# A change to a kernel

A Trainium2 kernel in raw Bass. Each change is traced through the code before it is run; then its result is given, and at the end why.

## The inputs

The reference program's inputs, by name, type and shape:

~~~text
x: float32 [625, 768]
src: int32 [10625]
dst: int32 [10625]
edge_type_3: int32 [10625]
edge_type_34: int32 [10625]
node_type_3: int32 [625]
L0_gnn_W_rel: float32 [34, 768, 768]
L0_gnn_W_root: float32 [768, 768]
L0_gnn_b_rgcn: float32 [768]
L0_gnn_W_gcn: float32 [768, 768]
L0_gnn_b_gcn: float32 [768]
L1_gnn_W1: float32 [768, 768]
L1_gnn_b1: float32 [768]
L1_gnn_W2: float32 [768, 768]
L1_gnn_b2: float32 [768]
L2_gnn_node_emb: float32 [3, 128]
L2_gnn_w_rel1: float32 [3, 896, 896]
L2_gnn_w_root1: float32 [896, 896]
L2_gnn_b1: float32 [896]
L2_gnn_w_rel2: float32 [3, 896, 768]
L2_gnn_w_root2: float32 [896, 768]
L2_gnn_b2: float32 [768]
L2_gnn_w_rel3: float32 [3, 768, 768]
L2_gnn_w_root3: float32 [768, 768]
L2_gnn_b3: float32 [768]
L3_gnn_W: float32 [768, 768]
L3_gnn_b: float32 [768]
~~~

## The kernel

This version passes the check below. Parts that the changes do not touch are left out, as marked.

~~~python
from collections import namedtuple
from contextlib import ExitStack
import concourse.bass as bass
from concourse import mybir
ALU = mybir.AluOpType
ACT = mybir.ActivationFunctionType
AX_X = mybir.AxisListType.X
F32 = mybir.dt.float32
F32R = mybir.dt.float32r
F16 = mybir.dt.float16
I32 = mybir.dt.int32
U16 = mybir.dt.uint16
N = 625
NT = 5
NP = N // NT
NPC = NP + 1
NC = NT * NPC
BANK = 512
PART = (NC // 4 * 2 + 2, NC - NC // 4 * 2 - 2)
LEFT = BANK - PART[0]
TILES_LEFT = BANK - 3 * NPC
NODES_LEFT = BANK - 3 * NP
E = 10625
EP = 125
EC = E // EP
SLOT = 128
LOT = 6
UNIT = 3
UNIT_COLS = UNIT * SLOT
EPS = 1e-5
def column(n_tile):
    return n_tile * NPC
def slots_of(keys, lot):
    return (E // (lot * SLOT) + keys + 1) * lot
def semaphores(nc, tag, ctx):
    made = []
    def clear():
        nc.clear_and_free_semaphores(made)
        nc.all_engine_barrier()
    ctx.callback(clear)
    def sem(name):
        made.append(nc.alloc_semaphore(f"{tag}_{name}"))
        return made[-1]
    return sem
def sort_edges(nc, tag, src, dst, etype, keys, lot, slot_src, slot_dst, lots, tile_of, first, aside):
    slots = slots_of(keys, lot)
    chunk = 17
    assert EC % chunk == 0 and slots <= BANK // 2
    with ExitStack() as ctx:
        def sb(name, shape, dt):
            return ctx.enter_context(nc.sbuf_tensor(f"{tag}_{name}", shape, dt))
# ... lines 52 to 62 left out
        before = sb("before", [EP, keys], F32)
# ... lines 64 to 82 left out
        ps_cnt = ctx.enter_context(nc.psum_tensor(f"{tag}_ps_cnt", [EP, 2, BANK // 2], F32))
        ps_slot = ctx.enter_context(nc.psum_tensor(f"{tag}_ps_slot", [SLOT, 2, BANK // 2], F32))
# ... lines 85 to 95 left out
        def _(sp):
            for i, a in enumerate((src, dst, etype)):
                sp.dma_start(raw[:, i, :], a.rearrange("(p c) -> p c", p=EP)).then_inc(loaded, 16)
# ... lines 99 to 115 left out
            def then(ins):
                chain[0] += 1
                ins.then_inc(step, 1)
                dve.wait_ge(step, chain[0])
# ... lines 120 to 160 left out
                def over_slots(row):
                    return row[:, at].unsqueeze(1).broadcast_to([EP, SLOT, chunk])
# ... lines 163 to 176 left out
        def _(pe):
# ... lines 178 to 182 left out
            for n in range(EC // chunk):
                aside_steps[1 + n](pe)
                pe.wait_ge(chunk_ready, n + 1)
                for c in range(chunk):
                    for i in range(2):
                        last = nc.tensor.matmul(ps_slot[:, i, 0:slots], at_slot[:, n % 2, i, :, c], is_tile[:, n % 2, c, :],
                                                start=(n == 0 and c == 0 and i == 0),
                                                stop=(n == EC // chunk - 1 and c == chunk - 1), skip_group_check=True)
                last.then_inc(chunk_used, 1)
            pe.wait_ge(chunk_used, EC // chunk)
            nc.tensor.nop().then_inc(done, 1)
def newton_rsqrt(v, then, out, d, tmp):
    then(v.tensor_tensor(tmp, out, out, ALU.mult))
    then(v.tensor_tensor(tmp, tmp, d, ALU.mult))
    then(v.tensor_scalar(tmp, tmp, -0.5, 1.5, ALU.mult, ALU.add))
    then(v.tensor_tensor(out, out, tmp, ALU.mult))
def row_statistics(v, stats, x, k):
    half = x.shape[2] // 2
    for i in range(2):
        last = v.bn_stats(stats[:, k, i, :], x[:, k, i * half:(i + 1) * half])
    return last
def row_scales(v, then, dve, inverted, rooted, count, moments, stats, var, rstd, tmp, tiles):
    at = slice(tiles[0], tiles[-1] + 1)
    for d in tiles:
        last = v.bn_aggr(moments[:, d, :], stats[:, d])
    then(last)
    then(v.tensor_scalar(var[:, at], moments[:, at, 1], EPS, None, ALU.add))
    v.reciprocal(rstd[:, at], var[:, at]).then_inc(inverted, 1)
    dve.wait_ge(rooted, count)
    newton_rsqrt(v, then, rstd[:, at], var[:, at], tmp[:, at])
def normalise_rows(nc, ctx, block, sem, x_dram, x, h, ident, spare_rows):
    width = x.shape[2]
    def sb(name, shape, dt):
        return ctx.enter_context(nc.sbuf_tensor(f"normal_{name}", shape, dt))
# ... lines 217 to 232 left out
    def _(sp):
        rows = x_dram.rearrange("(k p) f -> p k f", p=NP)
        for part in (slice(0, 112), slice(112, NP)):
            sp.dma_start(x[part], rows[part]).then_inc(x_loaded, 16)
        sp.wait_ge(spare_ready, 1)
        sp.dma_start(spare_rows.rearrange("(t p) f -> p t f", p=SLOT),
                     spare[:].unsqueeze(1).broadcast_to([SLOT, UNIT, width])).then_inc(spare_stored, 16)
        sp.wait_ge(spare_stored, 16)
    @block.gpsimd
    def _(pool):
        nc.gpsimd.memset(ident[:], 0.0).then_inc(ident_cleared, 1)
        pool.wait_ge(ident_cleared, 1)
        nc.gpsimd.affine_select(out=ident[:], in_=ident[:], compare_op=ALU.not_equal, fill=1.0, base=0,
                                pattern=[[-1, 128]], channel_multiplier=1).then_inc(ident_ready, 1)
        nc.gpsimd.memset(spare[:], 0.0).then_inc(spare_ready, 1)
    @block.scalar
    def _(act):
        nc.scalar.preload_act_table(ACT.Sqrt)
        act.wait_ge(inverted, 1)
        nc.scalar.activation(rstd[:], rstd[:], ACT.Sqrt).then_inc(rooted, 1)
# ... lines 253 to 255 left out
        def then(ins):
            chain[0] += 1
            ins.then_inc(step, 1)
            dve.wait_ge(step, chain[0])
# ... lines 260 to 271 left out
def load_rows(nc, block, sem, source, h, parts, dinv, adj_all, a, ones_f, ones):
# ... lines 273 to 281 left out
    def _(sp):
        for k in range(NT):
            sp.dma_start(h[:, k, 0:width], source[k * NP:(k + 1) * NP, :]).then_inc(loaded[k], 16)
    @block.gpsimd
    def _(pool):
        nc.gpsimd.memset(ones_f[:], 1.0).then_inc(ones_ready, 1)
        pool.wait_ge(ones_ready, 1)
        nc.gpsimd.tensor_copy(ones[:], ones_f[:]).then_inc(ones_ready, 1)
    @block.scalar
    def _(act):
        nc.scalar.preload_act_table(ACT.Sqrt)
        nc.scalar.copy(a[:], adj_all[:])
        for k in range(NT):
            act.wait_ge(rows_ready, k + 1)
            nc.scalar.copy(h_hi[:, k, 0:width], h[:, k, 0:width]).then_inc(hi_ready, 1)
        nc.scalar.copy(h_hi[:, :, width:wide], h[:, :, width:wide]).then_inc(hi_ready, 1)
    @block.vector
    def _(dve):
        v = nc.vector
        def scale(k):
            dve.wait_ge(loaded[k], 16)
            v.tensor_scalar(h[:, k, 0:width], h[:, k, 0:width], dinv[:, k:k + 1], None, ALU.mult).then_inc(rows_ready, 1)
        scale(0)
        for k in range(NT):
            if k < NT - 1:
                scale(k + 1)
            dve.wait_ge(hi_ready, k + 1)
            v.tensor_tensor(h_lo[:, k, 0:width], h[:, k, 0:width], h_hi[:, k, 0:width].bitcast(F32),
# ... lines 310 to 314 left out
RING = 3
def layer_buffers(nc, tag, ctx, width, out_width, mean):
    fc = width // 128
    made = {}
    def sb(name, shape, dt):
        made[name] = ctx.enter_context(nc.sbuf_tensor(f"{tag}_{name}", shape, dt))
# ... lines 321 to 337 left out
    made["ps_g"] = ctx.enter_context(nc.psum_tensor(f"{tag}_ps_g", [128, 2, 2 * BANK], F32))
    made["ps_o"] = ctx.enter_context(nc.psum_tensor(f"{tag}_ps_o", [128, 2, 2, BANK], F32))
    return made
def root_rows(nc, ctx, block, sem, normal, h, bias, w_root, ident, store_first, store_to):
    rows_normal, ident_ready = normal
    width = w_root.shape[0]
    fc = width // 128
    half = width // 2
    def sb(name, shape, dt):
        return ctx.enter_context(nc.sbuf_tensor(f"root_{name}", shape, dt))
# ... lines 348 to 358 left out
    ps_g = ctx.enter_context(nc.psum_tensor("root_ps_g", [128, 2 * BANK], F32))
    ps_o = ctx.enter_context(nc.psum_tensor("root_ps_o", [128, 2, 2, BANK], F32))
# ... lines 361 to 375 left out
    def nodes(cols):
        return cols.rearrange("p (k c) -> p k c", c=NP)
# ... lines 378 to 408 left out
    def _(act):
        nc.scalar.preload_act_table(ACT.Copy)
        act.wait_ge(bias_loaded, 16)
        nc.scalar.copy(bias_hi[:], bias_row[:]).then_inc(bias_hi_ready, 1)
# ... lines 413 to 427 left out
    def turn(pe, chunks):
        for f in chunks:
            if f:
                pe.wait_ge(g_raw_ready, f)
            else:
                pe.wait_ge(rows_normal, 1)
                pe.wait_ge(ident_ready, 1)
            for d in range(NT):
                at = NODES_LEFT + d * NP
                mm = t.transpose(ps_g[:, at:at + NP], h[:, d, f * 128:(f + 1) * 128], ident[0:NP, 0:NP])
            mm.then_inc(turned, 1)
    def products(pe, d):
# ... lines 440 to 444 left out
        for a in range(2):
# ... lines 446 to 449 left out
            for f in range(fc):
                if d == 0 and a == 0:
                    pe.wait_ge(g_ready, f + 1)
                    pe.wait_ge(w_ready, f + 1)
                for g, w in ((g_hi, w_hi), (g_hi, w_lo), (g_lo, w_hi)):
                    mm = t.matmul(out, g[:, f, d, 0:NP], w[:, f, cols], start=False, stop=(f == fc - 1 and g is g_lo))
        mm.then_inc(o_summed, 1)
    def step(*tiles, chunks=()):
        def run(pe):
            turn(pe, chunks)
            for d in tiles:
                products(pe, d)
        return run
    return step(chunks=range(2)), step(0, 1, chunks=range(2, fc)), step(2), step(3), step(4), step()
GROUPS = ((0, 1, 2), (3, 4))
LAG = 1
def layer(nc, block, sem, buffers, index, before, tag, h, parts, a, width, out_width, bias, w_rel, relations,
          adj=None, w_root=None, adj_all=None, dinv=None, relu=False, x=None, norm=False, next_scale=None,
          keep_rows=False, ident=None, store_to=None):
    mean = adj is not None
    fc = width // 128
    half = out_width // 2
    steps = relations + (w_root is not None)
    ring = RING
    h_hi, h_lo = parts
# ... lines 475 to 480 left out
    rows_split_before, weights_split_before, weights_before = before
    into_x = x is not None and not relu
    assert store_to is None or (into_x and steps == 1)
    def named(name, used=True):
        return sem(f"{tag}_{name}") if used else None
# ... lines 486 to 497 left out
    o_taken = named("o_taken")
    result_stored = named("result_stored", store_to is not None)
    inverted = named("inverted", norm)
    rooted = named("rooted", norm)
# ... lines 502 to 504 left out
    rows_split = named("rows_split", norm or relu)
    root = w_root is not None
    per = fc + 1 if mean else fc
    def sums_before(r):
        return (fc if root else 0) + r * per
    def step_of(r):
        return r + root
    def all_nodes(cols):
        return cols.rearrange("p (k c) -> p k c", c=NPC)[:, :, 0:NP]
    @block.sync
    def _(sp):
        def load_w(w, s):
            for f in range(fc):
                if f >= ring:
                    sp.wait_ge(w_ready, s * fc + f - ring + 1)
                elif not (isinstance(s, int) and s == 0):
                    sp.wait_ge(w_ready, s * fc - (fc - 1 - last_in(f)))
                sp.dma_start(w_raw[:, f % ring, :], w(f)).then_inc(w_loaded[f % ring], 16)
        def last_in(place):
            return max(f for f in range(fc) if f % ring == place)
        if weights_split_before is not None:
            sp.wait_ge(weights_split_before, weights_before)
        sp.dma_start(bias_rows, bias.unsqueeze(0).broadcast_to([NP, out_width])).then_inc(bias_loaded, 16)
        if root:
            load_w(lambda f: w_root[f * 128:(f + 1) * 128, :], 0)
        if mean:
            with sp.Fori(0, relations) as r:
                sp.wait_ge(a_ready, r + 1)
                sp.dma_start(a_raw[:], adj[bass.ds(r * NT, NT), :, :].rearrange("k p c -> p k c")).then_inc(a_loaded, 16)
                load_w(lambda f: w_rel[bass.ds(r, 1), f * 128:(f + 1) * 128, :].rearrange("a f o -> f (a o)"), step_of(r))
        elif relations:
            load_w(lambda f: w_rel[f * 128:(f + 1) * 128, :], 0)
        if store_to is not None:
            for d in range(NT):
                sp.wait_ge(o_taken, d + 1)
# ... lines 540 to 542 left out
    def _(act):
        def weights(s, f, uses):
            act.wait_ge(w_loaded[f % ring], 16 * (s * uses + f // ring + 1))
            if f == 0 and not (isinstance(s, int) and s == 0):
                act.wait_ge(o_summed, s * NT)
            nc.scalar.copy(w_hi[:, f, :], w_raw[:, f % ring, :]).then_inc(w_hi_ready, 1)
        def chunk(s, f, to, source, uses, which, k):
            weights(s, f, uses)
            act.wait_ge(which, k)
            nc.scalar.copy(to, source).then_inc(g_hi_ready, 1)
        def uses_of(f):
            return len([g for g in range(fc) if g % ring == f % ring])
# ... lines 555 to 570 left out
        elif relations:
            for f in range(fc):
                chunk(0, f, g_hi[:, f, :], ps_g[:, f % 2, LEFT:LEFT + NC], uses_of(f), g_summed, f + 1)
        if mean and adj_all is not None:
            act.wait_ge(g_summed, sums_before(relations))
            nc.scalar.copy(a[:], adj_all[:])
        if norm:
            for i, group in enumerate(GROUPS):
# ... lines 579 to 581 left out
                for d in group:
                    act.wait_ge(rows_ready, d + 1)
                    nc.scalar.activation(h_hi[:, d, 0:out_width], h[:, d, 0:out_width], ACT.Relu).then_inc(hi_ready, 1)
        elif x is None and relu:
            for d in range(NT):
                act.wait_ge(rows_ready, d + 1)
                nc.scalar.copy(h_hi[:, d, 0:out_width], h[:, d, 0:out_width]).then_inc(hi_ready, 1)
    @block.vector
    def _(dve):
        v = nc.vector
        chain = [0]
        def then(ins):
            chain[0] += 1
            ins.then_inc(step, 1)
            dve.wait_ge(step, chain[0])
        def w_low(s, f):
            dve.wait_ge(w_hi_ready, s * fc + f + 1)
            v.tensor_tensor(w_lo[:, f, :], w_raw[:, f % ring, :], w_hi[:, f, :].bitcast(F32),
                            ALU.subtract).then_inc(w_ready, 1)
        def g_low(s, f, source, only=lambda cols: cols):
            dve.wait_ge(g_hi_ready, s * fc + f + 1)
            v.tensor_tensor(only(g_lo[:, f, :]), only(source), only(g_hi[:, f, :].bitcast(F32)),
                            ALU.subtract).then_inc(g_ready, 1)
        def take(s, first, last):
            for d in range(NT):
                dve.wait_ge(o_summed, s * NT + d + 1)
                ps = ps_o[0:NP, d % 2, :, 0:half]
                to = (x if into_x else h)[:, d, 0:out_width].rearrange("p (a o) -> p a o", a=2)
                by = dinv[:, d:d + 1] if dinv is not None else 1.0
                base = bias_rows.rearrange("p (a o) -> p a o", a=2) if first and not into_x else to
                v.scalar_tensor_tensor(to, ps, by, base, ALU.mult, ALU.add).then_inc(o_taken, 1)
                if last:
                    dve.wait_ge(o_taken, s * NT + d + 1)
                    finish(d)
        def finish(d):
            rows = h[:, d, 0:out_width]
            if x is None:
                if relu:
                    v.tensor_scalar(rows, rows, 0.0, 1.0 if next_scale is None else next_scale[:, d:d + 1],
                                    ALU.max, ALU.mult).then_inc(rows_ready, 1)
                    dve.wait_ge(hi_ready, d + 1)
# ... lines 623 to 637 left out
        def normalise_group(i, group):
            at = slice(group[0], group[-1] + 1)
            row_scales(v, then, dve, inverted, rooted, i + 1, moments, stats, var, rstd, tmp, group)
            if next_scale is not None:
                then(v.tensor_tensor(rstd[:, at], rstd[:, at], next_scale[:, at], ALU.mult))
            for d in group:
                ins = v.tensor_scalar(h[:, d, 0:out_width], x[:, d, :], moments[:, d, 0:1], rstd[:, d:d + 1],
                                      ALU.subtract, ALU.mult)
                if not keep_rows:
                    ins.then_inc(rows_ready, 1)
            if keep_rows:
# ... lines 649 to 652 left out
        def lower_parts(group):
            for d in group:
                dve.wait_ge(hi_ready, d + 1)
                v.scalar_tensor_tensor(h_lo[:, d, 0:out_width], h[:, d, 0:out_width], 0.0,
                                       h_hi[:, d, 0:out_width].bitcast(F32), ALU.max, ALU.subtract).then_inc(rows_split, 1)
# ... lines 658 to 700 left out
    def _(pe):
        t = nc.tensor
        def products(s):
            for d in range(NT):
                if d >= 2:
                    pe.wait_ge(o_taken, s * NT + d - 1)
                elif not (isinstance(s, int) and s == 0):
                    pe.wait_ge(o_taken, s * NT)
                for a_half in range(2):
                    cols = slice(a_half * half, (a_half + 1) * half)
                    for f in range(fc):
                        if d == 0 and a_half == 0:
                            pe.wait_ge(g_ready, s * fc + f + 1)
                            pe.wait_ge(w_ready, s * fc + f + 1)
# ... lines 715 to 720 left out
        def wait_rows(k):
            pe.wait_ge(rows_split_before, k + 1)
        def over_edges(r, first):
            for f in range(fc):
# ... lines 725 to 729 left out
                for k in range(NT):
                    if not mean and f == 0:
                        wait_rows(k)
                    for part, rows in enumerate((h_hi, h_lo)):
                        for p in range(2):
                            at, cols = (LEFT, slice(0, PART[0])) if p == 0 else (BANK, slice(PART[0], NC))
                            mm = t.matmul(ps_g[:, buf, at:at + PART[p]], rows[:, k, f * 128:(f + 1) * 128],
                                          a[:, k, cols], start=(k == 0 and part == 0),
                                          stop=(k == NT - 1 and part == 1))
                mm.then_inc(g_summed, 1)
        if root:
# ... lines 741 to 766 left out
TWO = 2 * SLOT
def plan_units(nc, tag, dst, types, tile_of, lots, slot_src, slot_dst, units, src_index, row_index, row_inv, targets,
               plan, dinv):
    u_max = units
    with ExitStack() as ctx:
        def sb(name, shape, dt):
            return ctx.enter_context(nc.sbuf_tensor(f"{tag}_{name}", shape, dt))
# ... lines 774 to 791 left out
        rank = sb("rank", [u_max, N], F32)
        third = sb("third", [u_max, 1], F32)
        type_cnt = sb("type_cnt", [u_max, N], F32)
        rank_t = sb("rank_t", [NP, NT, u_max], F32)
# ... lines 796 to 820 left out
        ps_cnt = ctx.enter_context(nc.psum_tensor(f"{tag}_ps_cnt", [u_max, 2, BANK], F32))
        ps_t = ctx.enter_context(nc.psum_tensor(f"{tag}_ps_t", [NP, 2, BANK], F32))
        per_bank = BANK // cols
        ps_row = ctx.enter_context(nc.psum_tensor(f"{tag}_ps_row", [SLOT, 2, BANK], F32))
        ps_x = ctx.enter_context(nc.psum_tensor(f"{tag}_ps_x", [128, 2, 256], F32))
# ... lines 826 to 850 left out
        def _(sp):
            sp.dma_start(dst_i[:], dst.rearrange("(p c) -> p c", p=EP)).then_inc(loaded, 16)
            sp.wait_ge(lists_copied, 1)
            flat = targets.rearrange("u (t s) -> (u t) s", s=SLOT)
            sp.dma_start(flat[0:128, :], list_rows[:, 0, :]).then_inc(stored, 16)
            sp.dma_start(flat[128:UNIT * u_max, :], list_rows[0:UNIT * u_max - 128, 1, :]).then_inc(stored, 16)
            sp.wait_ge(stored, 32)
        @block.gpsimd
        def _(pool):
            def iota(to, pattern, channel=0, base=0):
                nc.gpsimd.iota(to, pattern, base=base, channel_multiplier=channel,
                               allow_small_or_imprecise_dtypes=True).then_inc(consts_ready, 1)
# ... lines 863 to 875 left out
        def _(act):
            nc.scalar.preload_act_table(ACT.Sqrt)
            act.wait_ge(inverted, 1)
            nc.scalar.activation(dinv[:], dinv[:], ACT.Sqrt).then_inc(rooted, 1)
        @block.vector
        def _(dve):
            chain = [0]
            def then(ins):
                chain[0] += 1
                ins.then_inc(step, 1)
                dve.wait_ge(step, chain[0])
# ... lines 887 to 915 left out
            then(v.tensor_tensor_scan(rank[:], present[:], zeros[:].broadcast_to([u_max, N]), 0.0, ALU.add, ALU.add))
            then(v.tensor_scalar(third[:], rank[:, N - 1:N], float(TWO), None, ALU.is_gt))
            then(v.tensor_scalar(rank[:], rank[:], -1.0 - (4 * SLOT - 1), None, ALU.add))
            then(v.tensor_tensor(rank[:], rank[:], present[:], ALU.mult))
# ... lines 920 to 947 left out
                def over_tiles(a):
                    return a[:, k, :].unsqueeze(2).broadcast_to([NP, u_max, UNIT])
# ... lines 950 to 964 left out
            then(v.tensor_scalar(row_cnt[:], row_cnt[:], 1.0, None, ALU.max))
            v.reciprocal(row_inv[:].rearrange("p (u t) -> p u t", t=UNIT), row_cnt[:])
            then(v.tensor_scalar(empty[:], row_dst[:], 0.0, None, ALU.is_lt))
            then(v.tensor_tensor(row_f[:], empty[:], spare[:].unsqueeze(1).broadcast_to([SLOT, u_max, UNIT]), ALU.mult))
# ... lines 969 to 977 left out
        def _(pe):
# ... lines 979 to 999 left out
            for k in range(NT):
                for i, a in enumerate((rank, type_cnt)):
                    t.transpose(ps_t[:, i, k * u_max:(k + 1) * u_max], a[:, k * NP:(k + 1) * NP], ident[0:u_max, 0:u_max])
            t.transpose(ps_x[0:1, 1, 0:u_max], third[:], ident[0:u_max, 0:u_max]).then_inc(turned, 1)
            for k in range(NT):
                pe.wait_ge(rows_ready, k + 1)
                for u in range(u_max):
                    at = u % per_bank * cols
                    mm = t.matmul(ps_row[:, u // per_bank, at:at + cols], is_slot[:, k % 2, :, u],
                                  load[:, k % 2, u].rearrange("p a t -> p (a t)"), start=(k == 0 and u % per_bank == 0),
                                  stop=(k == NT - 1 and u in (per_bank - 1, u_max - 1)), skip_group_check=True)
                mm.then_inc(rows_used, 1)
            pe.wait_ge(rows_used, NT)
# ... lines 1013 to 1017 left out
HALF = NC // 2
ONEHOTS = 8
COLUMNS = 5
Background = namedtuple("Background", "src dst etype kinds adj adj_all ident h node_types emb")
def add_means(nc, tag, units, w_rel, rows, sums, plan, src_index, slot_dst, row_index, row_inv, targets, second):
    width = rows.shape[1]
    fc = width // 128
# ... lines 1025 to 1028 left out
    key_units = keys // 2
    assert EC % COLUMNS == 0 and list_units + key_units <= w_rel.shape[0] and 2 * tiles2 <= 256
    with ExitStack() as ctx:
        def sb(name, shape, dt):
            return ctx.enter_context(nc.sbuf_tensor(f"{tag}_{name}", shape, dt))
# ... lines 1034 to 1047 left out
        bank = ctx.enter_context(nc.psum_tensor(f"{tag}_ps", [SLOT, 8, BANK], F32))
        ps_flat = bank[:].rearrange("p b c -> p (b c)")
        ps_y = [ps_flat[:, j * width:(j + 1) * width] for j in range(UNIT)]
        ps_g = bank[:, 5:7, :]
        ps_b = bank[:, 7, :]
# ... lines 1053 to 1081 left out
        before = sb("before", [EP, keys], F32)
# ... lines 1083 to 1103 left out
        w_ready = sem("w_ready")
        w_used = sem("w_used")
        g_summed = sem("g_summed")
        g_hi_ready = sem("g_hi_ready")
        g_ready = sem("g_ready")
        y_ready = sem("y_ready")
        y_free = sem("y_free")
        waited = sem("waited")
        edges_loaded = sem("edges_loaded")
# ... lines 1113 to 1126 left out
        def count(eng):
            return eng.value_load(plan[0:1, 3, 0:1], min_val=1, max_val=units - 1)
        def unit(u):
            return nc.s_assert_within(u, 0, units - 2, skip_runtime_bounds_check_because="units - 1 bounds their number")
        def tile_number(i):
            return nc.s_assert_within(i, 0, tiles2 - 1, skip_runtime_bounds_check_because="all edges fit tiles2 tiles")
        def key_number(k):
            return nc.s_assert_within(k, 0, keys - 1, skip_runtime_bounds_check_because="two keys for each of key_units units")
        def tiles_of(eng, k):
            first = eng.value_load(counts[0:1, 0, bass.ds(k, 1)], min_val=0, max_val=tiles2 - 1)
            number = eng.value_load(counts[0:1, 1, bass.ds(k, 1)], min_val=1, max_val=tiles2)
            return first, first + number
        def has_third(eng, u):
            return eng.value_load(plan[0:1, 1, bass.ds(u, 1)], min_val=0, max_val=1)
        def if_third(eng, third, body):
            with eng.If(third):
                body(3)
            with eng.Else():
                body(2)
        def per_bank(tiles):
            return BANK // (tiles * SLOT)
        def sums_in_bank(i, tiles):
            per = per_bank(tiles)
            to = bank[:, 3 + i - 2, :] if is_spare(i) else ps_g[:, i % 2, :]
            return to[:, 0:per * tiles * SLOT].rearrange("p (c s) -> p c s", c=per)
        def is_spare(i):
            return i in (2, 3)
        assert fc % 2 == 0 and fc <= 3 * per_bank(2)
        block = ctx.enter_context(nc.Block())
        @block.sync
        def _(sp):
            def load(u, first):
                kind = sp.value_load(plan[0:1, 0, bass.ds(u, 1)], min_val=0, max_val=w_rel.shape[0] - 1)
                if not first:
                    sp.wait_ge(picked, u)
                sp.dma_start(list_now[:], targets[bass.ds(u, 1), :].broadcast_to([SLOT, UNIT_COLS])).then_inc(list_loaded, 16)
                for f in range(fc):
                    if not first:
                        sp.wait_ge(w_ready, fc * u - fc + f + 1)
                    sp.dma_start(w_raw[:, f, :], w_rel[bass.ds(kind, 1), f * 128:(f + 1) * 128, :].rearrange("a f o -> f (a o)"))\
                        .then_inc(w_loaded[f], 16)
            for i, a in enumerate((second.src, second.dst, second.etype)):
# ... lines 1169 to 1183 left out
        def _(pool):
            def wait(semaphore, value):
                pool.wait_ge(semaphore, value)
                pool.sem_inc(waited, 1)
            def gather(u, n):
                nc.gpsimd.tensor_copy(src_now[:], src_index[:, bass.ds(UNIT * u, UNIT)]).then_inc(index_ready, 1)
                wait(index_ready, n)
                for j in range(UNIT):
                    nc.gpsimd.indirect_dma_start(out=e_raw[:, j, :], out_offset=None, in_=rows,
                                                 in_offset=bass.IndirectOffsetOnAxis(ap=src_now[:, j:j + 1], axis=0))\
                        .then_inc(gathered[j], 16)
            def scatter(u, n, third):
                nc.gpsimd.tensor_copy(row_now[:], row_index[:, bass.ds(UNIT * u, UNIT)]).then_inc(index_ready, 1)
                wait(index_ready, n)
                wait(y_ready, 2 * u + 4)
                def add(tiles):
                    for j in range(tiles):
                        nc.gpsimd.indirect_dma_start(out=sums, in_=y[:, j, :], in_offset=None, compute_op=ALU.add,
                                                     out_offset=bass.IndirectOffsetOnAxis(ap=row_now[:, j:j + 1], axis=0))\
                            .then_inc(scattered[j], 16)
                if_third(pool, third, add)
            def added(u, third, thirds):
                for j in range(2):
                    pool.wait_ge(scattered[j], 16 * u + 16)
                pool.sem_inc(waited, 1)
                with pool.If(third):
                    pool.wait_ge(scattered[2], 16 * thirds)
                    pool.sem_inc(waited, 1)
            def thirds_to(u):
                return pool.value_load(plan[0:1, 2, bass.ds(u, 1)], min_val=0, max_val=units)
            def iota(to, pattern):
                nc.gpsimd.iota(to, pattern, base=0, channel_multiplier=0,
                               allow_small_or_imprecise_dtypes=True).then_inc(consts_ready, 1)
            nc.gpsimd.nop().then_inc(y_free, 1)
            gather(0, 1)
            iota(key_iota[:], [[1, keys]])
# ... lines 1220 to 1233 left out
            scatter(0, 4, has_third(pool, 0))
            rest = pool.value_load(plan[0:1, 3, 1:2], min_val=0, max_val=units - 3)
            with pool.Fori(0, rest) as n:
                u = nc.s_assert_within(n, 0, units - 4, skip_runtime_bounds_check_because="units - 1 bounds their number")
                wait(e_ready, UNIT * u + 3 * UNIT)
                gather(u + 3, 2 * u + 5)
                added(u, has_third(pool, u), thirds_to(u))
                nc.gpsimd.nop().then_inc(y_free, 1)
                scatter(u + 1, 2 * u + 6, has_third(pool, u + 1))
            rest = pool.value_load(plan[0:1, 3, 1:2], min_val=0, max_val=units - 3)
            last = nc.s_assert_within(rest, 0, units - 3, skip_runtime_bounds_check_because="units - 1 bounds their number")
            added(last, has_third(pool, last), thirds_to(last))
            nc.gpsimd.nop().then_inc(y_free, 1)
            scatter(last + 1, 2 * last + 5, has_third(pool, last + 1))
            added(last + 1, has_third(pool, last + 1), thirds_to(last + 1))
        @block.scalar
        def _(act):
            nc.scalar.preload_act_table(ACT.Copy)
            def split_e(u, j):
                act.wait_ge(gathered[j], 16 * u + 16)
                nc.scalar.copy(e_hi[:, j, :], e_raw[:, j, :]).then_inc(e_hi_ready, 1)
            def split_w(u, f):
                act.wait_ge(w_loaded[f], 16 * u + 16)
                nc.scalar.copy(w_hi[:, f, :], w_raw[:, f, :]).then_inc(w_hi_ready, 1)
            def copy_key(k):
                act.wait_ge(key_counted, k + 1)
                nc.scalar.copy(cnt[:, bass.ds(k, 1), :].rearrange("p a c -> p (a c)"), ps_b[0:NP, 0:HALF])\
                    .then_inc(key_copied, 1)
            def one_unit(u, key_pair=None):
                third = has_third(act, u)
                def split_g(tiles):
                    per = per_bank(tiles)
                    for f in range(0, fc, per):
                        act.wait_ge(g_summed, fc * u + f + per)
                        nc.scalar.copy(g_hi[:, f:f + per, 0:tiles * SLOT], sums_in_bank(f // per, tiles)).then_inc(g_hi_ready, per)
                        if f == 0:
                            split_w(u, fc - 1)
                if_third(act, third, split_g)
                for j in range(UNIT):
                    split_e(u + 1, j)
                for f in range(fc - 1):
                    act.wait_ge(w_used, fc * u + f + 1)
                    split_w(u + 1, f)
                if key_pair is not None:
                    copy_key(key_number(2 * key_pair))
                def take_y(tiles):
                    act.wait_ge(w_used, fc * u + fc)
                    act.wait_ge(y_free, u + 1)
                    for j in range(tiles):
                        ins = nc.scalar.activation(y[:, j, :], ps_y[j], ACT.Copy,
                                                   scale=row_inv[:, bass.ds(UNIT * u + j, 1)])
                    ins.then_inc(y_ready, 2)
                if_third(act, third, take_y)
                if key_pair is not None:
                    copy_key(key_number(2 * key_pair + 1))
            for j in range(UNIT):
                split_e(0, j)
            for f in range(fc - 1):
                split_w(0, f)
            nc.scalar.nop().then_inc(y_ready, 2)
            nc.scalar.nop().then_inc(key_copied, 1)
            with act.Fori(0, list_units) as n:
                one_unit(unit(n))
            with act.Fori(0, key_units) as n:
                one_unit(unit(n + list_units), n)
            with act.Fori(list_units + key_units, count(act)) as n:
                one_unit(unit(n))
        @block.vector
        def _(dve):
            v = nc.vector
            chain = [0]
            def then(ins):
                chain[0] += 1
                ins.then_inc(step, 1)
                dve.wait_ge(step, chain[0])
            def positions():
                dve.wait_ge(edges_loaded, 48)
                then(v.tensor_copy(val[:], raw[:]))
                then(v.tensor_scalar(node_tile[:], val[:, 0:2, :], float(NP), None, ALU.is_ge))
                for j in range(2, NT):
                    then(v.scalar_tensor_tensor(node_tile[:], val[:, 0:2, :], float(j * NP), node_tile[:],
                                                ALU.is_ge, ALU.add))
                then(v.scalar_tensor_tensor(loads[:, 0, :], node_tile[:, 0, :], float(-NP), val[:, 0, :], ALU.mult, ALU.add))
                then(v.tensor_tensor(loads[:, 1, :], node_tile[:, 1, :], val[:, 1, :], ALU.add))
                then(v.tensor_scalar(upper[:], loads[:, 1, :], float(HALF), None, ALU.is_ge))
                then(v.scalar_tensor_tensor(loads[:, 1, :], upper[:], float(-HALF), loads[:, 1, :], ALU.mult, ALU.add))
                then(v.tensor_scalar(loads[:], loads[:], 1.0, None, ALU.add))
                then(v.scalar_tensor_tensor(key[:], val[:, 2, :], float(NT), node_tile[:, 0, :], ALU.mult, ALU.add))
                then(v.scalar_tensor_tensor(key[:], key[:], 2.0, upper[:], ALU.mult, ALU.add))
                dve.wait_ge(consts_ready, 5)
                then(v.tensor_tensor(is_key, key_iota[:].unsqueeze(2).broadcast_to([EP, keys, EC]),
                                     key[:].unsqueeze(1).broadcast_to([EP, keys, EC]), ALU.is_equal))
                then(v.tensor_tensor_scan(place, is_key.rearrange("p k c -> p (k c)"),
                                          zero[:].broadcast_to([EP, keys * EC]), 0.0, ALU.add, ALU.add))
                ends = running[:, :, EC - 1]
                then(v.tensor_copy(part_cnt[:, 0:1], ends[:, 0:1]))
                v.tensor_tensor(part_cnt[:, 1:keys], ends[:, 1:keys], ends[:, 0:keys - 1], ALU.subtract).then_inc(counted, 1)
                dve.wait_ge(summed, 1)
                then(v.tensor_scalar(total_i[:], ps_b[0:EP, 256 + keys:256 + 2 * keys], float(SLOT - 1), None, ALU.add))
                then(v.tensor_scalar(total_i[:], total_i[:], 7, None, ALU.logical_shift_right))
                then(v.tensor_scalar(tiles_f[:], total_i[:], 1.0, None, ALU.max))
                then(v.tensor_tensor_scan(tiles_end[:], tiles_f[:], zero[:].broadcast_to([EP, keys]), 0.0, ALU.add, ALU.add))
                then(v.tensor_tensor(base[:], tiles_end[:], tiles_f[:], ALU.subtract))
                then(v.tensor_copy(counts[0:1, 0, :], base[0:1, :]))
                then(v.tensor_copy(counts[0:1, 1, :], tiles_f[0:1, :]))
                then(v.scalar_tensor_tensor(before[:], base[:], float(SLOT), ps_b[0:EP, 256:256 + keys], ALU.mult, ALU.add))
                then(v.tensor_scalar(before[:], before[:], 1.0, None, ALU.subtract))
                then(v.tensor_tensor(before[:, 1:keys], before[:, 1:keys], ends[:, 0:keys - 1], ALU.subtract))
                for k in range(keys):
                    ins = v.scalar_tensor_tensor(running[:, k, :], running[:, k, :], before[:, k:k + 1], is_key[:, k, :],
                                                 ALU.add, ALU.mult)
                then(ins)
                left = keys
                while left > 1:
                    low = left // 2
                    then(v.tensor_tensor(place[:, 0:low * EC], place[:, 0:low * EC], place[:, (left - low) * EC:left * EC],
                                         ALU.add))
                    left -= low
                then(v.tensor_copy(pos_i[:], place[:, 0:EC]))
                then(v.tensor_scalar(hi_i[:], pos_i[:], 7, None, ALU.logical_shift_right))
                then(v.tensor_scalar(lo_i[:], pos_i[:], SLOT - 1, None, ALU.bitwise_and))
                then(v.tensor_copy(hi[:], hi_i[:]))
                then(v.tensor_copy(slot_of[:], lo_i[:]))
                dve.wait_ge(consts_ready, 9)
            def columns(n):
                dve.wait_ge(columns_used, n + 1)
                at = bass.ds(COLUMNS * n, COLUMNS)
                v.tensor_tensor(is_slot[:], slot_iota[:], slot_of[:, at].unsqueeze(1).broadcast_to([EP, SLOT, COLUMNS]),
                                ALU.is_equal)
                for c in range(COLUMNS):
                    col = bass.ds(COLUMNS * n + c, 1)
                    for i in range(2):
                        ins = v.tensor_scalar(is_tile[:, c, i, :], tile_iota[:], hi[:, col], loads[:, i, col],
                                              ALU.is_equal, ALU.mult)
                ins.then_inc(columns_ready, 1)
            def take_lists():
                dve.wait_ge(lists_summed, 1)
                v.tensor_scalar(slot_src2[:], ps_b[:, 0:tiles2], 1.0, None, ALU.subtract).then_inc(lists_taken, 1)
                v.tensor_scalar(slot_dst2[:], ps_b[:, tiles2:2 * tiles2], 1.0, None, ALU.subtract).then_inc(lists_taken, 1)
                dve.wait_ge(lists_taken, 2)
            def key_onehots(k):
                first, end = tiles_of(dve, k)
                with dve.Fori(first, end) as n:
                    i = tile_number(n)
                    dve.wait_ge(onehots_free, i + 1)
                    at = bass.ds(i, 1)
                    v.tensor_scalar(is_src[:, i % ONEHOTS, :], node_iota[:, 0:NP], slot_src2[:, at], None, ALU.is_equal)
                    v.tensor_scalar(is_dst[:, i % ONEHOTS, :], node_iota[:], slot_dst2[:, at], None,
                                    ALU.is_equal).then_inc(onehots_ready, 1)
            def make_pick(u):
                dve.wait_ge(list_loaded, 16 * u + 16)
                for j in range(UNIT):
                    ins = v.tensor_scalar(pick[:, j, :], list_now[:], slot_dst[:, bass.ds(UNIT * u + j, 1)], None,
                                          ALU.is_equal)
                ins.then_inc(picked, 1)
            def split_e(u, j):
                dve.wait_ge(e_hi_ready, UNIT * u + j + 1)
                v.tensor_tensor(e_lo[:, j, :], e_raw[:, j, :], e_hi[:, j, :].bitcast(F32), ALU.subtract)\
                    .then_inc(e_ready, 1)
            def split_w(u, f):
                dve.wait_ge(w_hi_ready, fc * u + f + 1)
                v.tensor_tensor(w_lo[:, f, :], w_raw[:, f, :], w_hi[:, f, :].bitcast(F32), ALU.subtract)\
                    .then_inc(w_ready, 1)
            def one_unit(u, beside=None):
                third = has_third(dve, u)
                def split_g(tiles):
                    per = per_bank(tiles)
                    for f in range(0, fc, per):
                        dve.wait_ge(g_hi_ready, fc * u + f + per)
                        at = slice(0, tiles * SLOT)
                        v.tensor_tensor(g_lo[:, f:f + per, at], sums_in_bank(f // per, tiles),
                                        g_hi[:, f:f + per, at].bitcast(F32), ALU.subtract).then_inc(g_ready, per)
                        if f == 0:
                            split_w(u, fc - 1)
                if_third(dve, third, split_g)
                make_pick(u + 1)
                for j in range(UNIT):
                    split_e(u + 1, j)
                if beside is not None:
                    beside()
                for f in range(fc - 1):
                    split_w(u + 1, f)
            v.engine_nop().then_inc(g_ready, 2)
            positions()
            make_pick(0)
            for j in range(UNIT):
                split_e(0, j)
            for f in range(fc - 1):
                split_w(0, f)
            with dve.Fori(0, list_units) as n:
                one_unit(unit(n), lambda: columns(n))
            take_lists()
            with dve.Fori(0, key_units) as n:
                def pair():
                    for b in range(2):
                        key_onehots(key_number(2 * n + b))
                one_unit(unit(n + list_units), pair)
            with dve.Fori(list_units + key_units, count(dve)) as n:
                one_unit(unit(n))
            dve.wait_ge(types_loaded, 32)
            then(v.tensor_copy(type_f[:], type_i[:]))
            for t in range(emb_count):
                ins = v.tensor_scalar(is_type[:, t, :], type_f[:], float(t), None, ALU.is_equal)
            then(ins)
            for t in range(emb_count):
                for k in range(NT):
                    to = second.h[:, k, width:width + emb_dim]
                    if t == 0:
                        ins = v.tensor_scalar(to, emb_rows[:, t, :], is_type[:, t, k:k + 1], None, ALU.mult)
                    else:
                        ins = v.scalar_tensor_tensor(to, emb_rows[:, t, :], is_type[:, t, k:k + 1], to, ALU.mult, ALU.add)
                then(ins)
            dve.wait_ge(key_copied, keys + 1)
            adj_all = second.adj_all
            flat = adj_all[:].rearrange("p k c -> p (k c)")
            by_type = cnt.rearrange("p (t a) c -> p t (a c)", t=second.kinds)
            for t in range(1, second.kinds):
                then(v.tensor_tensor(flat, by_type[:, 0, :] if t == 1 else flat, by_type[:, t, :], ALU.add))
            for k in range(NT):
                own = adj_all[:, k, column(k):column(k) + NP]
                v.tensor_tensor(own, own, second.ident[0:NP, 0:NP], ALU.add)
        @block.tensor
        def _(pe):
            t = nc.tensor
            def columns(n):
                pe.wait_ge(columns_ready, n + 1)
                for c in range(COLUMNS):
                    mm = t.matmul(ps_b[:, 0:2 * tiles2], is_slot[:, :, c], is_tile[:, c, :, :].rearrange("p a t -> p (a t)"),
                                  start=False, stop=False, skip_group_check=True)
                mm.then_inc(columns_used, 1)
            def count_key(k):
                pe.wait_ge(key_copied, k + 1)
                t.matmul(ps_b[0:NP, 0:2], zeros[:, 0:NP], zeros[:, 0:2], start=True, stop=False, skip_group_check=True)
                first, end = tiles_of(pe, k)
                with pe.Fori(first, end) as n:
                    i = tile_number(n)
                    pe.wait_ge(onehots_ready, i + 1)
                    t.matmul(ps_b[0:NP, 0:HALF], is_src[:, i % ONEHOTS, :], is_dst[:, i % ONEHOTS, :],
                             start=False, stop=False, skip_group_check=True).then_inc(onehots_free, 1)
                t.matmul(ps_b[0:NP, 0:2], zeros[:, 0:NP], zeros[:, 0:2], start=False, stop=True, skip_group_check=True)\
                    .then_inc(key_counted, 1)
            def one_unit(u, key_pair=None):
                third = has_third(pe, u)
                def sums_and_products(tiles):
                    cols = tiles * SLOT
                    pe.wait_ge(picked, u + 1)
                    pe.wait_ge(e_ready, UNIT * u + UNIT)
                    per = per_bank(tiles)
                    for f in range(fc):
                        i = f // per
                        if f % per == 0 and is_spare(i):
                            pe.wait_ge(y_ready, 2 * u + 2)
                        elif f % per == 0:
                            pe.wait_ge(g_ready, fc * u + max(i - 3, 0) * per + 2)
                        sums = sums_in_bank(f // per, tiles)[:, f % per, :]
                        for j in range(UNIT):
                            for part, e in enumerate((e_hi, e_lo)):
                                mm = t.matmul(sums, e[:, j, f * 128:(f + 1) * 128], pick[:, j, 0:cols],
                                              start=(j == 0 and part == 0), stop=(j == UNIT - 1 and part == 1))
                        if f % per == per - 1:
                            mm.then_inc(g_summed, per)
                    pe.wait_ge(y_ready, 2 * u + 2)
                    for f in range(fc):
                        if f == fc - 1 and key_pair is not None:
                            count_key(key_number(2 * key_pair))
                        pe.wait_ge(g_ready, fc * u + (max(f, 3) if tiles > 2 else f) + 3)
                        pe.wait_ge(w_ready, fc * u + f + 1)
                        for j in range(tiles):
                            at = slice(j * SLOT, (j + 1) * SLOT)
                            for g, w in ((g_hi, w_hi), (g_hi, w_lo), (g_lo, w_hi)):
                                for o0, o1 in (((0, 512), (512, width)) if j % 2 == 0 else ((0, 256), (256, width))):
                                    opens = (j * width + o0) % BANK == 0
                                    mm = t.matmul(ps_y[j][:, o0:o1], g[:, f, at], w[:, f, o0:o1],
                                                  start=(f == 0 and opens and g is g_hi and w is w_hi),
                                                  stop=(f == fc - 1 and g is g_lo), skip_group_check=True)
                        mm.then_inc(w_used, 1)
                if_third(pe, third, sums_and_products)
            pe.wait_ge(consts_ready, 6)
            pe.wait_ge(counted, 1)
            t.matmul(ps_b[0:EP, 256:256 + keys], lower[:], part_cnt[:], start=True, stop=True, skip_group_check=True)
            t.matmul(ps_b[0:EP, 256 + keys:256 + 2 * keys], ones[:], part_cnt[:], start=False, stop=True,
                     skip_group_check=True).then_inc(summed, 1)
            t.nop().then_inc(columns_used, 1)
            t.nop().then_inc(onehots_free, ONEHOTS)
            with pe.Fori(0, list_units) as n:
                one_unit(unit(n))
                columns(n)
            t.matmul(ps_b[:, 0:2], zeros[:], zeros[:, 0:2], start=False, stop=True, skip_group_check=True)\
                .then_inc(lists_summed, 1)
            pe.wait_ge(lists_taken, 2)
            with pe.Fori(0, key_units) as n:
                one_unit(unit(n + list_units), n)
                count_key(key_number(2 * n + 1))
            with pe.Fori(list_units + key_units, count(pe)) as n:
                one_unit(unit(n))
def gnn_kernel(nc, d, out):
    dim = d["x"].shape[1]
    wide = dim + d["L2_gnn_node_emb"].shape[1]
    types0 = d["L0_gnn_W_rel"].shape[0]
    types2 = d["L2_gnn_w_rel1"].shape[0]
    units = slots_of(types0, UNIT) // UNIT
    adj2 = nc.dram_tensor("adj2", (types2 * NT, NP, NC), U16, kind="Internal").ap()
    targets = nc.dram_tensor("targets", (units, UNIT_COLS), F32, kind="Internal").ap()
    rows0 = nc.dram_tensor("rows0", (N, dim), F32, kind="Internal").ap()
    sums0 = nc.dram_tensor("sums0", (N + UNIT_COLS, dim), F32, kind="Internal").ap()
    with ExitStack() as ctx:
        x = ctx.enter_context(nc.sbuf_tensor("x_rows", [NP, NT, dim], F32))
        h = ctx.enter_context(nc.sbuf_tensor("h_rows", [NP, NT, wide], F32))
        ident = ctx.enter_context(nc.sbuf_tensor("ident", [128, 128], F32))
        adj_all = ctx.enter_context(nc.sbuf_tensor("adj_all", [NP, NT, NC], U16))
        dinv = ctx.enter_context(nc.sbuf_tensor("dinv", [NP, NT], F32))
        with ExitStack() as part:
            def sb(name, shape, dt):
                return part.enter_context(nc.sbuf_tensor(name, shape, dt))
            slot_src = sb("s0_slot_src", [SLOT, UNIT * units], F32)
            slot_dst = sb("s0_slot_dst", [SLOT, UNIT * units], F32)
            src_index = sb("s0_src_index", [SLOT, UNIT * units], I32)
            row_index = sb("s0_row_index", [SLOT, UNIT * units], I32)
            row_inv = sb("s0_row_inv", [SLOT, UNIT * units], F32)
            plan = sb("s0_plan", [1, 4, units], I32)
            with ExitStack() as early:
                lots = early.enter_context(nc.sbuf_tensor("s0_lots", [EP, types0], F32))
                tile_of = early.enter_context(nc.sbuf_tensor("s0_tile_of", [EP, EC], F32))
                sort_edges(nc, "s0_sort", d["src"], d["dst"], d["edge_type_34"], types0, UNIT, slot_src, slot_dst,
                           lots, tile_of,
                           first=lambda where, block, sem: normalise_rows(nc, where, block, sem, d["x"], x, h, ident,
                                                                          sums0[N:N + UNIT_COLS, :]),
                           aside=lambda where, block, sem, normal: root_rows(nc, where, block, sem, normal, h,
                                                                             d["L0_gnn_b_rgcn"], d["L0_gnn_W_root"],
                                                                             ident, rows0, sums0[0:N, :]))
                plan_units(nc, "s0_plan", d["dst"], types0, tile_of, lots, slot_src, slot_dst, units, src_index,
                           row_index, row_inv, targets, plan, dinv)
            add_means(nc, "l0_means", units, d["L0_gnn_W_rel"], rows0, sums0, plan, src_index, slot_dst, row_index,
                      row_inv, targets, Background(d["src"], d["dst"], d["edge_type_3"], types2, adj2, adj_all, ident, h,
                                                   d["node_type_3"], d["L2_gnn_node_emb"]))
        parts = [ctx.enter_context(nc.sbuf_tensor(f"h_{part}", [NP, NT, wide], F32R)) for part in ("hi", "lo")]
        a = ctx.enter_context(nc.sbuf_tensor("a", [NP, NT, NC], F32R))
# ... lines 1571 to 1575 left out
        before = (rows_split, None, 0)
        index = 0
        def next_layer(*args, **how):
            nonlocal before, index
            before = layer(nc, block, sem, buffers, index, before, *args, **how)
            index += 1
        def gcn(tag, w, b, **how):
            next_layer(tag, h, parts, a, dim, dim, d[b], d[w], 1, dinv=dinv, **how)
        def rgcn(i, width, out_width, **how):
            next_layer(f"l2{i}", h, parts, a, width, out_width, d[f"L2_gnn_b{i}"], d[f"L2_gnn_w_rel{i}"], types2,
                       adj=adj2, w_root=d[f"L2_gnn_w_root{i}"], ident=ident, relu=True, **how)
# ... lines 1587 to 1593 left out
_INS = ["x", "src", "dst", "edge_type_3", "edge_type_34", "node_type_3", "L0_gnn_W_rel", "L0_gnn_W_root",
# ... lines 1595 to 1597 left out
def kernel(**inputs):
# ... lines 1599 to 1604 left out
    for name in _INS:
        a = _np.ascontiguousarray(inputs[name])
        arrays[f"in_{name}"] = a
        aps[name] = nc.dram_tensor(f"in_{name}", a.shape, _mybir.dt.from_np(a.dtype), kind="ExternalInput").ap()
    out = nc.dram_tensor("out_0", arrays["in_x"].shape, F32, kind="ExternalOutput").ap()
# ... lines 1610 to 1613 left out
~~~

## The check

Each version is built for the chip and then run in the instruction-level simulator with its race detector on. The run must end, and the outputs must be finite and agree with the reference within bounds. A version can fail by a data race, a semaphore race, a deadlock, NaN or inf, wrong values, a read of memory that it has not written, or a refusal by the build. The simulator fills memory that was never written with NaN and refuses most reads of bytes that still belong to an earlier tile. The race detector takes semaphore waits and drains, with what follows from them, as order. Queue order serves between TensorE's matmuls and transposes, except in the row-tile case below; on another engine it does not order a compute instruction's write after an earlier compute instruction's read, whatever the distance. It also counts as data races, when nothing orders them, two engines on one PSUM bank and 32-partition quadrant, reads included; two matmuls from different row tiles of one tiling mode into one bank and quadrant; and two Pool instructions in which different Q7 cores both read or both write the same 16 partitions, the cores being counted from each operand's start partition. A wait on an engine's compute instruction covers its earlier compute instructions. Most reads of SBUF or PSUM bytes last written under another tensor's name are refused, padding included.

## Change 1, to the kernel above

~~~diff
--- before.py
+++ after.py
@@ -1276,14 +1276,10 @@
                     split_w(u + 1, f)
                 if key_pair is not None:
                     copy_key(key_number(2 * key_pair))
-                def take_y(tiles):
-                    act.wait_ge(w_used, fc * u + fc)
-                    act.wait_ge(y_free, u + 1)
-                    for j in range(tiles):
-                        ins = nc.scalar.activation(y[:, j, :], ps_y[j], ACT.Copy,
-                                                   scale=row_inv[:, bass.ds(UNIT * u + j, 1)])
-                    ins.then_inc(y_ready, 2)
-                if_third(act, third, take_y)
+                act.wait_ge(w_used, fc * u + fc)
+                act.wait_ge(y_free, u + 1)
+                nc.scalar.activation(y[:, 1, :], ps_y[1], ACT.Copy, scale=row_inv[:, bass.ds(UNIT * u + 1, 1)])\
+                    .then_inc(y_ready, 1)
                 if key_pair is not None:
                     copy_key(key_number(2 * key_pair + 1))
             for j in range(UNIT):
@@ -1413,6 +1409,13 @@
                     beside()
                 for f in range(fc - 1):
                     split_w(u + 1, f)
+                def take_y(tiles):
+                    dve.wait_ge(w_used, fc * u + fc)
+                    dve.wait_ge(y_free, u + 1)
+                    for j in range(0, tiles, 2):
+                        ins = v.tensor_scalar(y[:, j, :], ps_y[j], row_inv[:, bass.ds(UNIT * u + j, 1)], None, ALU.mult)
+                    ins.then_inc(y_ready, 1)
+                if_third(dve, third, take_y)
             v.engine_nop().then_inc(g_ready, 2)
             positions()
             make_pick(0)
~~~

### Trace

1. The diff, in its order.
   - Hunk 1, scalar engine, `one_unit`: the two- or three-tile `take_y` under `if_third` goes. In its place stand the same two waits (`w_used`, `y_free`), one activation from `ps_y[1]` to `y[:, 1, :]` with scale column `UNIT * u + 1`, and `y_ready` +1 instead of +2.
   - Hunk 2, vector engine, end of `one_unit`: a new `take_y` under `if_third` with the same two waits. It runs `tensor_scalar` for j in `range(0, tiles, 2)`, reads `ps_y[0]` (and `ps_y[2]` with a third tile), writes `y[:, j, :]`, and adds +1 to `y_ready` after the last.

2. Sizes. The output splits are `((0, 512), (512, width))` and `((0, 256), (256, width))`. A matmul output fits one bank of 512 fp32 columns. With j = 1 the second piece runs from column width+256 to 2*width, and must be one bank. The first piece of j = 1 begins at `width`. `fc % 2 == 0` and `fc <= 3 * per_bank(2)`, where `per_bank(2)` is 512 // 256 = 2, give fc of 2, 4 or 6. The split at 512 with a remainder needs width above 512, so fc = 6 and width = 768.

3. Places of the products in `ps_flat`.
   - `ps_y[0]`: columns 0 to 767, that is bank 0 whole and bank 1 columns 0 to 255.
   - `ps_y[1]`: columns 768 to 1535, that is bank 1 columns 256 to 511 and bank 2 whole.
   - `ps_y[2]`: columns 1536 to 2303, that is bank 3 whole and bank 4 columns 0 to 255.
   
   Bank 1 is therefore shared by tiles 0 and 1. Each tile spans 128 partitions, all four quadrants.

4. Semaphore arithmetic of `y_ready`. The scalar engine opens with `nop().then_inc(y_ready, 2)`. After unit 0 it is 2+1+1 = 4, and `scatter(0, ...)` waits for 2*0+4 = 4. After unit 5 it is 14, and the wait is 2*5+4 = 14. Can one engine run ahead and fill in for the other? For unit u+1 either engine needs `w_used` at 6u+12. The tensor engine starts those products only after `pe.wait_ge(y_ready, 2 * u + 2)` with u+1, which is 2u+4, and that takes both increments of unit u. No run-ahead exists; the last unit follows the same count.

5. Does the vector engine deadlock in the new wait? In unit 0 it waits for `w_used` 6. By then it has supplied `split_g`, all six `split_w` of the unit, the pick and the lower parts for unit 1, and `columns(0)`, whose `columns_used` 1 comes from the tensor engine's opening nop. Its `split_w(1, f)` for f = 0..4 waits for scalar copies that come before the scalar take. The products of unit 0 ask for nothing later on the vector queue. In a key unit both `key_onehots` calls precede the take. The second may need onehots freed by `count_key(2n+1)`, which needs `key_copied` 2n+2; the scalar engine's `copy_key(2n)` comes before its own take, so this moves too.

6. `y_free` under the new order. For unit u+1 the take needs u+2, which the Pool loop gives at trip u after `wait(e_ready, UNIT * u + 3 * UNIT)`, 3u+9. The vector engine reaches 3(u+3) = 3u+9 in unit u+1 by `split_e(u + 2, j)`, which is printed before its `take_y`. The trip also needs `added(u)`, which hangs on `y_ready` 2u+4, already complete. Unit 0 uses Pool's first nop. The tail after the loop gives the final increment without an extra e wait. No cycle.

7. Operands. `tensor_scalar` has one tensor input in PSUM and a [P, 1] scalar from `row_inv` in SBUF, legal for VectorE. `row_inv` was written in `plan_units`, before this block. The declaration of `y` is in the left-out lines; its slices are the same ones written before. Both engines write disjoint `y` rows, and earlier scatter reads are closed by `y_free`.

8. Is the PSUM hazard with the tensor engine closed? Next unit's first sums go to banks 5 and 6; spare banks 3 and 4 wait for `y_ready` 2u+4, which covers both readers. The next products, into banks 0 to 4, wait for it too. `copy_key` reads bank 7, apart from the vector reads.

9. Is anything between the two readers themselves? Scalar side: `wait_ge(w_used, 6)`, `wait_ge(y_free, 1)`, activation from `ps_y[1]`, banks 1 and 2. Vector side: `wait_ge(w_used, 6)`, `wait_ge(y_free, 1)`, `tensor_scalar` from `ps_y[0]`, banks 0 and 1. Both waits are on third engines (tensor and Pool). Candidates for an order: the vector engine also waited for `w_hi_ready` up to 6*1+5 = 11, set by scalar copies printed before the scalar take, so that covers nothing after them. The scalar engine, before its take, waits for nothing of the vector engine later than the e, w and g parts consumed by `w_used` 6. After its take the scalar engine signals `y_ready`, which the vector engine never waits on; the vector take signals the same semaphore, which the scalar engine never waits on.

10. So the read of bank 1 by ScalarE and the read of bank 1 by VectorE are unordered, in all four quadrants, from unit 0 on. Disjoint columns do not help: the Trainium skill's PSUM page says two engines on one bank and quadrant collide, reads against reads included, and that ScalarE-read with VectorE-read was measured to raise the error even at disjoint columns. Before the change the scalar engine alone read banks 0 to 4 here, so the pair did not arise.

11. Could key units add an order? `copy_key(2n+1)` follows the scalar take, and the vector engine waits on `key_copied` only after all units. In any case list units come first and have no such pair.

12. Weighing: counts, deadlock paths, operand rules and buffer reuse close. The unordered pair on bank 1 does not close on any schedule, and it arises at unit 0. The forecast is a data race by PSUM bank conflict between the scalar read of `ps_y[1]` and the vector read of `ps_y[0]`.

Verdict before the run: it fails with a data race (chance of passing: 4 in 100).

### Result

The version failed with a data race.

~~~text
PsumBankConflict: PSUM bank conflict (core 0): DVE READ(l0_means_ps) and the earlier Activation READ(l0_means_ps) both use PSUM bank 1, partitions 0-31, and nothing orders them: the earlier instruction is Activation instruction #50 and engine DVE is only synchronized with Activation instructions through #49.
Prior Instruction I-2526 : ACT Activation out=[dt.float32@l0_means_y_set+768:[[2304, 128], [1, 768]]] in=[dt.float32@l0_means_ps_set+768:[[4096, 128], [1, 768]], 0, dt.float32@s0_row_inv_set:R[Activation_tmp_2524][[186, 128], [1, 1]], 0] func=ActivationFunctionType.Copy  update:S[l0_means_y_ready]++1
Current Instruction I-3175 : DVE TensorScalarPtr out=[dt.float32@l0_means_y_set:[[2304, 128], [1, 768]]] in=[dt.float32@l0_means_ps_set:[[4096, 128], [1, 768]], dt.float32@s0_row_inv_set:R[DVE_tmp_3180][[186, 128], [1, 1]]] op0=AluOpType.mult reverse0=False op1=AluOpType.bypass reverse1=False apply_transpose=False is_tensor_scalar_addr=False is_scalar_tensor_tensor=False is_tensor_tensor_scan=False negate_second_output=False 
~~~

## Trying a fix

Step 10 found it: I-2526 is the scalar read of `ps_y[1]` (offset 768), I-3175 the vector read of `ps_y[0]`; both use bank 1. DVE is synchronized through Activation #49, not #50. Only tile 0 must wait; tile 2's banks 3 and 4 can stay parallel.

~~~diff
--- before.py
+++ after.py
@@ -1413,5 +1413,7 @@
                     dve.wait_ge(w_used, fc * u + fc)
                     dve.wait_ge(y_free, u + 1)
-                    for j in range(0, tiles, 2):
+                    for j in reversed(range(0, tiles, 2)):
+                        if j == 0:
+                            dve.wait_ge(y_ready, 2 * u + 3)
                         ins = v.tensor_scalar(y[:, j, :], ps_y[j], row_inv[:, bass.ds(UNIT * u + j, 1)], None, ALU.mult)
                     ins.then_inc(y_ready, 1)
~~~

Before either take of unit u, `y_ready` is 2u+2, and the vector increment follows the new wait, so only the scalar read can supply 2u+3. Tile 2 goes first, in banks 3 and 4; the last instruction still signals for both tiles. The scalar take needs only `w_used` and `y_free` plus earlier work whose vector parts precede this wait, so no cycle appears. The remaining risk is another fault hidden behind unit 0. Chance of passing: 91 in 100.

The patched version passed the check.

The pass confirms that one wait, at `2 * u + 3`, orders the two bank 1 reads without a cycle; the patched version was not run on a chip. It cures the fault. It gives up the overlap of tile 0's read with tile 1's, the whole overlap in a two-tile unit. "Only tile 0 must wait" is one choice: the scalar read of `ps_y[1]` could wait for tile 0's instead.

## Why change 1 failed

The deciding rule is in the Trainium skill's PSUM page and the message alike: two engines on one bank and 32-partition quadrant must be ordered, reads against reads included. Before the change one engine took every tile, so the bank that tiles 0 and 1 share had a single reader. The page measured ScalarE-read with VectorE-read on trn2 as `PSUM_COLLISION` (status 1004), mostly with wrong data read, so on a chip this version would be at risk of that error and of wrong data whenever the two reads overlap in time. That is not run for this kernel.

The trace in hindsight. The forecast was right. Step 3 decided it by placing tiles 0 and 1 in one shared bank, and steps 9 and 10 by finding no wait between their readers. Recounted, `y_ready` 4 after unit 0 and 14 after unit 5, `e_ready` 3u+9 and `w_hi_ready` 11 all hold. The sentence in step 10 that the scalar engine alone read banks 0 to 4 holds for the takes only: the vector engine's `split_g` already read sums in banks 3 and 4, ordered after the scalar copies by `g_hi_ready`. That does not touch bank 1. The message confirms the width of 768 inferred in step 2, and its row of 2304 for `y` (3 * 768) agrees with the layout whose declaration step 7 lacked. The failing run stopped at the race. The patched version keeps the takes on both engines, with one wait more, and ran to the end, which bears out the absence of deadlock argued in steps 5 and 6.

To carry over. When the evacuation of adjacent PSUM tiles is divided between ScalarE and VectorE, compute each tile's first and last bank from its start and width. A tile that is not a whole number of banks can share a bank with its neighbour, and then even two reads of disjoint columns need an order where they touch the same 32-partition quadrant.
